# A change to a kernel

A Trainium2 kernel in raw Bass for eight cores. Each change is traced through the code before it is run; then its result is given, and at the end why.

## The inputs

From the reference program:

~~~python
kernel_name = 'mk_adaln_d1_jaxref_r8_4d2b70'
~~~

The reference program's inputs, by name, type and shape, before any split over the cores:

~~~text
L0_attn_x: float32 [8, 512, 128]
L0_attn_Wqkv: float32 [384, 128]
L0_attn_Wg: float32 [16, 128]
L0_attn_bg: float32 [16]
L0_attn_Wb: float32 [16, 128]
L0_attn_bb: float32 [16]
L0_attn_Wout: float32 [128, 128]
L0_ffn_norm1_w: float32 [128]
L0_ffn_norm2_w: float32 [128]
L0_ffn_wq: float32 [128, 128]
L0_ffn_wk: float32 [128, 128]
L0_ffn_wv: float32 [128, 128]
L0_ffn_wo: float32 [128, 128]
L0_ffn_router_w: float32 [128, 8]
L0_ffn_sh_gate: float32 [128, 256]
L0_ffn_sh_up: float32 [128, 256]
L0_ffn_sh_down: float32 [256, 128]
L0_ffn_e_gate: float32 [8, 128, 256]
L0_ffn_e_up: float32 [8, 128, 256]
L0_ffn_e_down: float32 [8, 256, 128]
L0_c: float32 [8, 128]
L0_wmod: float32 [128, 768]
~~~

## The kernel

This version passes the check below. Parts that the changes do not touch are left out, as marked.

~~~python
from contextlib import ExitStack
import concourse.bass as bass
from concourse import mybir
F32 = mybir.dt.float32
BF16 = mybir.dt.bfloat16
F32R = mybir.dt.float32r
ALU = mybir.AluOpType
ACT = mybir.ActivationFunctionType
AX = mybir.AxisListType.X
AXY = mybir.AxisListType.XY
P = 128
def adaln_block(nc, x, c, wmod, w_in, w_out, biases, w_attn, w_rout, norms, w_experts, out):
    T, D = x.shape
    H = (w_in.shape[1] - 3 * D) // 2
    DH = D // H
    NT = T // P
    E = w_rout.shape[1]
    FF = w_experts.shape[2] // 3
    NF = FF // P
    NE = E + 1
    LN_EPS, RMS_EPS, L2_EPS = 1e-5, 1e-6, 1e-12
    SCALE = float(DH) ** -0.5
    assert D == P and NT * P == T
    NSEG = P // H
    L = T // NSEG
    C = DH
    N = L // C
    R = 2 * DH
    HALF = N // 2
    PAIRED = 3
    PAIRED0 = 2
    WARM_START = 10
    WARM_H = 4
    WARM_TRANSFERS = 7
    WARM_SCORES = 1
    WARM_NORM = 4
    RHS_AT = 2
    NO = 4
    QPART = (0, 0, 0, 1, 1, 2)
    KPART = (0, 1, 2, 0, 1, 0)
    ROWS = DH * len(QPART)
    MROWS = 3
    NP = H // 2
    HT, TPH = T // 2, NT // 2
    NU = 2 * TPH
    PLACED = 2
    GP = 3
    GC = DH + 1
    NM = NE * NF
    LAG = 10
    NA = 8
    NGU = 4
    FIRST_WEIGHED = (3, 5)
    WPARTS = 2
    rows_dram = nc.dram_tensor("score_rows", [2, NP - PLACED, 2, DH, len(QPART), T], BF16, kind="Internal").ap()
    comb_dram = nc.dram_tensor("combine_rows", [2, TPH * E, P], F32, kind="Internal").ap()
    top = ExitStack()
    with top:
        def sem(name):
            return top.enter_context(nc.semaphore(name))
        def sb(name, shape, dt=F32, stack=top):
            return stack.enter_context(nc.sbuf_tensor(name, shape, dt))
        psum = top.enter_context(nc.psum_tensor("psum", [P, 8, 512], F32))
        def bank(i):
            return psum[:, i, :]
        x_tok = sb("x_tok", [P, NT, D])
        rows = sb("rows", [P, 4, D])
        ident = sb("ident", [P, P])
# ... lines 69 to 89 left out
        gb_col = sb("gb_col", [P, 1])
# ... lines 91 to 160 left out
        with ExitStack() as gdn:
            def gb(name, shape, dt=F32):
                return sb(name, shape, dt, gdn)
# ... lines 164 to 172 left out
            PPS = sum(N * (C - j) * R for j in range(C))
# ... lines 174 to 201 left out
            TB = C * HALF * R * DH
# ... lines 203 to 207 left out
            SS, SD = (NSEG - 1) * DH * DH, (NSEG - 1) * D
# ... lines 209 to 223 left out
        def fb(name, shape, dt=F32):
            return sb(name, shape, dt, ffn)
# ... lines 226 to 237 left out
        rest = fb("rest", [P, 2, T])
        negm = fb("negm", [P, 2, TPH, 2])
        mrest = fb("mrest", [P, 2, 2, TPH, 2])
        NX = 4
        mrows = fb("mrows", [P, 2, HT], BF16)
        ex = fb("ex", [P, NX, 2, 2 * HT])
        cb_first = fb("cb_first", [P, E, TPH, P])
        after = ex[:, :, :, :].rearrange("p b k t -> p (b k t)")
        SL = max(NGU * HT, 2 * 2 * HT)
        sl = after[:, 0:NGU * HT].rearrange("p (b t) -> p b t", t=HT)
        cb = (cb_first, after[:, SL:SL + E * HT].rearrange("p (e t n) -> p e t n", e=E, n=P))
        hid = ks[:, :, :, :].rearrange("p g j t -> p (g j t)").bitcast(F32).rearrange("p (b t) -> p b t", t=HT)
        NH = hid.shape[1]
        ct = fb("ct", [P, 2, HT])
        rc = fb("rc", [P, TPH, 2 * GP])
        ctx = fb("ctx", [P, NT, D])
        ctxT = fb("ctxT", [P, T])
        x3 = fb("x3", [P, NT, D])
        h2T = fb("h2T", [P, T])
        rt = fb("rt", [P, 5, TPH, E])
        r1 = fb("r1", [P, 8, TPH])
        comb = fb("comb", [P, TPH, E])
        combT = fb("combT", [TPH * E, P])
        h2_hi = fb("h2_hi", [P, T], F32R)
        h2_lo = fb("h2_lo", [P, T], F32R)
        act_hi = fb("act_hi", [P, NA, HT], F32R)
        act_lo = fb("act_lo", [P, NA, HT], F32R)
        dT = fb("dT", [P, T])
        s_ao = sem("attention1_out")
# ... lines 267 to 286 left out
        s_ring = sem("ring_units")
# ... lines 288 to 296 left out
        s_pv = sem("weighted_values")
# ... lines 298 to 303 left out
        s_lgm = sem("logits_less_max")
        s_lge = sem("logits_exp")
        s_dd = sem("top_two_difference")
        s_de = sem("top_two_exp")
        s_cm = sem("combine_weights")
        s_cmT = sem("combT_out")
        s_cst = sem("combine_stored")
        s_cld = [[sem(f"combine_spread{h}_{i}") for i in range(4)] for h in range(2)]
        s_gu = sem("gate_and_up_products")
        s_sl = sem("silu")
        s_whi = sem("expert_weights_high")
        s_wlo = sem("expert_weights_low")
        s_h2hi = sem("h2_high")
        s_h2lo = sem("h2_low")
        s_prod = sem("silu_times_up")
        s_wtd = sem("expert_hidden_weighted")
# ... lines 320 to 322 left out
        s_dn = sem("expert_down")
        s_dT = sem("dT_out")
        s_fin = sem("block_out")
        s_st = sem("stored")
        s_normw = sem("norm_weights_scaled")
        NWA, NWF = 3, 3
        turns = [(h, p) for h in range(2) for p in range(NP)]
        NW = len(turns)
# ... lines 331 to 337 left out
        TAIL = (("context_rows", 1, 3), ("output_projection", 6, 4), ("residual", 6, 4), ("rms", 7, 6),
# ... lines 339 to 343 left out
        LAST_SLOT = max(at for _, at, _ in TAIL)
        FIRST_TAIL = (NP + 2) * NU + 4
        def tail_at(h, slot):
            return [(kind, h, 0) for kind, *at in TAIL if at[h] == slot]
        def attention_window(w):
            steps = []
            for i in range(NU):
                steps += tail_at(0, w * NU + i - FIRST_TAIL)
                if w + 1 < PLACED and i in (0, 2):
                    steps.append(("place_q" if i == 0 else "place_k", w + 1, 0))
                if i % 2 == 0 and 0 <= w - 3 < NW:
                    steps.append(("values", w - 3, i // 2))
                    if i == 2 and w - 3 == groups[group_of[w - 3]][-1]:
                        steps.append(("weighted", group_of[w - 3], 0))
                if i % 2 == 1 and 0 <= w - 2 < NW:
                    steps.append(("shifted", w - 2, i // 2))
                if i == 2 and 0 <= w - 1 < NW:
                    steps += [("split", w - 1, 0), ("maxima", w - 1, 0)]
                    if w >= 2 and w - 2 < WPARTS * NE:
                        steps.append(("weights_low", (w - 2) // WPARTS, (w - 2) % WPARTS))
                    steps.append(("beside", w - 1, 0))
                if i == 3 and 0 <= w - 3 < NW and w - 3 == groups[group_of[w - 3]][-1]:
                    steps.append(("context", group_of[w - 3], 0))
                if i == 2 and w % WPARTS == 1 and w // WPARTS < NE:
                    steps.append(("weights_high", w // WPARTS, 0))
                if w < NW:
                    steps.append(("scores", w, i))
            return steps
        def expert_steps():
            last = NW - 1
            steps = [("values", last, 0)]
            for slot in range((NW + 2) * NU - FIRST_TAIL, LAST_SLOT + 1):
                steps += tail_at(0, slot)
            steps += [("gate_up", 0, 0), ("values", last, 1), ("weighted", len(groups) - 1, 0), ("silu", 0, 0), ("gate_up", 1, 0), ("silu", 1, 0)]
            weighed = hidden = 0
            for u in range(2 * NM + LAG):
                if 2 <= u < 2 * NM:
                    steps += [("gate_up", u, 0), ("silu", u, 0)]
                if u == 2:
                    steps.append(("context", len(groups) - 1, 0))
                steps += tail_at(1, u)
                for h in range(2):
                    late = u - h * NM - FIRST_WEIGHED[h] + 1
                    limit = min(h * NM + NF + max(2 * late, 0), (h + 1) * NM, u)
                    while h * NM <= weighed < limit:
                        if weighed % NM >= NF:
                            steps.append(("weigh", weighed, 0))
                        weighed += 1
                while hidden < min(u - 1, max(weighed - (u < 2 * NM), NF)):
                    steps.append(("hidden", hidden, 0))
                    hidden += 1
                if u >= LAG:
                    steps.append(("down", u - LAG, 0))
                if u - LAG == NM + 1:
                    steps.append(("down_out", 0, 0))
                if u - LAG == NM + 9:
                    steps.append(("block_out", 0, 0))
            return steps + [("down_out", 1, 0), ("block_out", 1, 0)]
        order = [("place_q", 0, 0), ("place_k", 0, 0)]
        for w in range(NW + 2):
            order += attention_window(w)
        left = [step for e in range(NE) for step in [("weights_high", e, 0)] + [("weights_low", e, i) for i in range(WPARTS)] if step not in order]
        order += left
        order += expert_steps()
        readers = {"place_q": (s_rel_act, "place_q"), "place_k": (s_rel_act, "place_k"), "maxima": (s_rel_act, "maxima"),
                   "scores": (s_rel_dve, "scores"), "context": (s_rel_dve, "context"),
                   "context_rows": (s_rel_act, "context_rows"), "output_projection": (s_rel_dve, "residual"),
                   "h2_rows": (s_rel_act, "h2_rows"), "logits": (s_rel_dve, "best_logit"),
                   "combine_rows": (s_rel_dve, "combine_out"), "block_out": (s_rel_dve, "block_out")}
        second_down = ("down", NM, 0)
        ring = [u for u in order if u[0] in readers or u == second_down]
        place_of = {u: i for i, u in enumerate(ring)}
        def released(u):
            reader, kind = readers[u[0]]
            until = order.index((kind, u[1], u[2])) + 1
            kinds = [k for r, k in readers.values() if r is reader]
            return reader, sum(1 + (s[0] == "place_k" and s[1] > 0) for s in order[:until] if s[0] in kinds)
        def ring_bank(u):
            return bank(place_of[u] % 3)
        def tiles(h):
            return range(h * TPH, (h + 1) * TPH)
        def half_of(h):
            return slice(h * HT, (h + 1) * HT)
        block = top.enter_context(nc.Block())
        @block.sync
        def _(sp):
            sp.dma_start(x_tok[:, :, :], x.rearrange("(t p) d -> p t d", p=P)).then_inc(s_x, 16)
            sp.dma_start(w_in_sb[:, :], w_in).then_inc(s_w, 16)
            sp.dma_start(bias_sb[:, :], biases).then_inc(s_w, 16)
            sp.dma_start(w_out_sb[:, :], w_out).then_inc(s_w, 16)
            sp.dma_start(w_attn_sb[:, :, :], w_attn).then_inc(s_wf, 16)
            sp.dma_start(w_rout_sb[:, :], w_rout).then_inc(s_wf, 16)
            sp.dma_start(norm_w[:, :], norms).then_inc(s_wf, 16)
            sp.wait_ge(s_oT, 1)
            for e in range(2):
                sp.dma_start(w_raw[:, e, :], w_experts[:, e, :]).then_inc(s_we[e], 16)
            def store(i, first, n, part, broadcast, ready, value):
                sp.wait_ge(ready, value)
                src = parts[PLACED * 2 * DH:P, i, part:part + 1, :] if broadcast else parts[PLACED * 2 * DH:P, i, part:part + n, :]
                if broadcast and n > 1:
                    src = src.broadcast_to([P - PLACED * 2 * DH, n, T])
                dst = rows_dram[i].rearrange("p g d r t -> (p g d) r t")
                sp.dma_start(dst[:, first:first + n, :], src).then_inc(s_stored[i], 16)
            store(0, 0, 3, 0, True, s_p1, 1)
            store(1, 5, 1, 0, True, s_p1, 2)
            store(0, 3, 2, 1, True, s_p2, 1)
            store(1, 3, 2, 0, False, s_p2, 2)
            store(0, 5, 1, 2, True, s_p3[0], 1)
            store(1, 0, 3, 0, False, s_p3[1], 1)
            sp.wait_ge(s_rows_set, 1)
            for i in range(2):
                sp.wait_ge(s_stored[i], 16 * 3)
                for g in range(2):
                    dst = (ks[:, g] if i else qs)[64 * g:64 * g + ROWS, PLACED:NP, :]
                    sp.dma_start(dst, rows_dram[i, :, g].rearrange("p d r t -> (d r) p t")).then_inc(s_spread[i], 16)
            for e in range(2, NE):
                sp.wait_ge(s_wlo, WPARTS * (e - 1))
                sp.dma_start(w_raw[:, e % 2, :], w_experts[:, e, :]).then_inc(s_we[e % 2], 16)
            for h in range(2):
                sp.wait_ge(s_cmT, h + 1)
                sp.dma_start(comb_dram[h], combT[:, :]).then_inc(s_cst, 16)
                sp.wait_ge(s_cst, 16 * (h + 1))
                if h:
                    sp.wait_ge(s_pv, 2 * NW)
                spread = comb_dram[h].rearrange("(t e) n -> e t n", e=E)
                per = E // 4
                for e in range(E):
                    sp.dma_start(cb[h][:, e], spread[e].partition_broadcast(P)).then_inc(s_cld[h][e // per], 16)
            for tt in range(NT):
                sp.wait_ge(s_fin, tt + 1)
                sp.dma_start(out[tt * P:(tt + 1) * P, :], x_tok[:, tt, :]).then_inc(s_st, 16)
            sp.wait_ge(s_st, 16 * NT)
            sp.wait_ge(s_cst, 32)
        @block.gpsimd
        def _(pool):
            done = [0]
            def link(ins):
                done[0] += 1
                ins.then_inc(s_pch, 1)
                pool.wait_ge(s_pch, done[0])
# ... lines 484 to 493 left out
            pool.wait_ge(s_const, 4 + E)
            def root(s_from, value, src, small, dst, s_to):
                n = dst.shape[1]
                pool.wait_ge(s_from, value)
                link(pool.tensor_tensor(above[:, 0:n], src, eps_wide[:, small, 0:n], ALU.add))
                pool.tensor_tensor(dst, above[:, 0:n], minus_half[:, 0:n], ALU.pow).then_inc(s_to, 1)
# ... lines 500 to 544 left out
            for i in range(PAIRED):
                pool.wait_ge(s_tb, C + 2 * i + 2)
                pool.tensor_tensor(tb[:, 1, 2 * i], tb[:, 1, 2 * i], tb[:, 1, 2 * i + 1], ALU.add).then_inc(s_tb_pairs, 1)
            link(pool.memset(v_ext[:, :, :, :], 0.0))
            for j in range(GP):
# ... lines 550 to 552 left out
            for n in range(1, N - 1):
# ... lines 554 to 557 left out
                pool.tensor_tensor(oprod[:, n % NO], py[:, n, :, DH:R].unsqueeze(2).broadcast_to([P, C, R, DH]),
                                   sh[:, n].unsqueeze(1).broadcast_to([P, C, R, DH]), ALU.mult).then_inc(s_op, 1)
            pool.wait_ge(s_pps, 2)
            link(pool.memset(qs[:, PLACED:NP, :], 0.0))
            for g in range(2):
                own, other = slice(64 * g, 64 * (g + 1)), slice(64 * (1 - g), 64 * (2 - g))
                link(pool.memset(ks[own, g, PLACED:NP, :], 1.0))
                link(pool.memset(ks[other, g, :, :], 0.0))
            pool.sem_inc(s_rows_set, 1)
            root(s_var2, NT, mv[:, :, 1], 0, rstd[:, :], s_rstd2)
            root(s_rms, NT, sums[:, :], 1, rstd_f[:, :], s_rmss)
            def split_maxima(w):
                pool.wait_ge(*released(("scores", w, NU - 1)))
                if w >= 2:
                    pool.wait_ge(s_ring, place_of[("maxima", w - 2, 0)] + 1)
                hi, mid, lo = (mpad[:, w % 2].rearrange("p t (g c) -> p t g c", g=2)[:, :, :, ROWS + i] for i in range(MROWS))
                m, a, b = negm[:, w % 2], mrest[:, w % 2, 0], mrest[:, w % 2, 1]
                link(pool.tensor_copy(hi, m))
                link(pool.tensor_tensor(a, m, hi, ALU.subtract))
                link(pool.tensor_copy(mid, a))
                pool.tensor_tensor(lo, a, mid, ALU.subtract).then_inc(s_mpart, 1)
            def maxima_beside(w):
                h, p = turns[w]
                pool.wait_ge(*released(("maxima", w, 0)))
                if p >= PLACED:
                    pool.wait_ge(s_spread[0], 32)
                pool.tensor_tensor(qs[:, p, half_of(h)], mrows[:, w % 2, :], qs[:, p, half_of(h)], ALU.add).then_inc(s_beside, 1)
            def weights_low(e, i):
                pool.wait_ge(s_whi, e + 1)
                piece = slice(i * 3 * FF // WPARTS, (i + 1) * 3 * FF // WPARTS)
                pool.tensor_tensor(w_lo[:, e, piece], w_raw[:, e % 2, piece], w_hi[:, e, piece], ALU.subtract).then_inc(s_wlo, 1)
            def hidden_low(u):
                pool.wait_ge(s_ahi, u + 1)
                pool.tensor_tensor(act_lo[:, u % NA, :], hid[:, u % NH, :], act_hi[:, u % NA, :], ALU.subtract).then_inc(s_alo, 1)
            for kind, a, b in order:
                if kind == "split":
# ... lines 594 to 612 left out
        def _(act):
# ... lines 614 to 660 left out
            def by_token_out(turn, g):
                act.wait_ge(s_t1, turn + 1)
                dst = tok16[:, g // 2, :, :, 4 * (g % 2):4 * (g % 2) + 4].rearrange("t s h r -> t r (s h)")
                act.activation(dst, psum[0:L, g, :].rearrange("t (r c) -> t r c", r=4), ACT.Copy).then_inc(s_tok, 1)
# ... lines 665 to 690 left out
            def placed_q(p):
                u = ("place_q", p, 0)
                act.wait_ge(s_ring, place_of[u] + 1)
                act.activation(qs[:, p, :], ring_bank(u), ACT.Copy).then_inc(s_rel_act, 1)
            def placed_k(p):
                u = ("place_k", p, 0)
                act.wait_ge(s_ring, place_of[u] + 1)
                for g in range(1 if p == 0 else 2):
                    own = slice(64 * g, 64 * (g + 1))
                    act.activation(ks[own, g, p, :], ring_bank(u)[own], ACT.Identity, bias=ones_rows[own, 0:1]).then_inc(s_rel_act, 1)
            def maxima_out(w):
                u = ("maxima", w, 0)
                act.wait_ge(s_ring, place_of[u] + 1)
                if w >= 2:
                    act.wait_ge(s_beside, w - 1)
                act.activation(mrows[:, w % 2, :], ring_bank(u)[:, 0:HT], ACT.Copy).then_inc(s_rel_act, 1)
            def exponentials(n):
                act.wait_ge(s_x2, n + 1)
                if n >= NX:
                    act.wait_ge(s_pv, n - NX + 1)
                act.activation(ex[:, n % NX], psum[:, 3 + 2 * (n % 2):5 + 2 * (n % 2), :], ACT.Exp, scale=SCALE).then_inc(s_ex, 1)
            def weighted(g):
                if g == len(groups) - 1:
                    act.activation(pause[:, :], eps_wide[:, 0, 0:1], ACT.Silu)
                act.wait_ge(s_pv, 2 * groups[g][-1] + 2)
                if g >= 2:
                    act.wait_ge(s_ring, place_of[("context", g - 2, 0)] + 1)
                act.activation(ct[:, g % 2, :], bank(7)[:, 0:HT], ACT.Copy).then_inc(s_ct, 1)
            def weights_high(e):
                act.wait_ge(s_we[e % 2], 16 * (e // 2 + 1))
                act.activation(w_hi[:, e, :], w_raw[:, e % 2, :], ACT.Copy).then_inc(s_whi, 1)
            def context_rows_out(h):
                u = ("context_rows", h, 0)
                act.wait_ge(s_ring, place_of[u] + 1)
                act.activation(ctxT[:, half_of(h)], ring_bank(u)[:, 0:HT], ACT.Copy).then_inc(s_rel_act, 1)
            def squares(h):
                for tt in tiles(h):
                    act.wait_ge(s_x3, tt + 1)
                    act.activation(t512[:, tt, :], x3[:, tt, :], ACT.Square, accum_out=sums[:, tt:tt + 1]).then_inc(s_rms2, 1)
            def h2_rows_out(h):
                u = ("h2_rows", h, 0)
                act.wait_ge(s_ring, place_of[u] + 1)
                act.activation(h2T[:, half_of(h)], ring_bank(u)[:, 0:HT], ACT.Copy, scale=norm_w[:, 1:2]).then_inc(s_rel_act, 1)
                act.wait_ge(*released(u))
                act.activation(h2_hi[:, half_of(h)], h2T[:, half_of(h)], ACT.Copy).then_inc(s_h2hi, 1)
            def silu(u):
                act.wait_ge(s_gu, u + 1)
                act.activation(sl[:, u % NGU, :], bank(3 + u % NGU)[:, 0:HT], ACT.Silu).then_inc(s_sl, 1)
            def hidden_high(u):
                if u % NM < NF:
                    act.wait_ge(s_prod, u + 1)
                else:
                    act.wait_ge(s_wtd, u + 1 - (u // NM + 1) * NF)
                if u >= NA:
                    act.wait_ge(s_dn, u - NA + 1)
                act.activation(act_hi[:, u % NA, :], hid[:, u % NH, :], ACT.Copy).then_inc(s_ahi, 1)
            for kind, a, b in order:
# ... lines 748 to 765 left out
                elif kind == "logits_exp":
                    act.wait_ge(s_lgm, a + 1)
                    act.activation(rt[:, 1], rt[:, 0], ACT.Exp).then_inc(s_lge, 1)
                elif kind == "difference_exp" and a == 0:
                    act.wait_ge(s_dd, 1)
                    act.activation(r1[:, 5, :], r1[:, 4, :], ACT.Exp).then_inc(s_de, 1)
                elif kind == "silu":
                    silu(a)
                elif kind == "hidden":
                    hidden_high(a)
                elif kind == "down_out":
                    act.wait_ge(s_dn, (a + 1) * NM)
                    src = ring_bank(second_down) if a else bank(7)
                    act.activation(dT[:, half_of(a)], src[:, 0:HT], ACT.Copy, scale=gb_col[:, 0:1]).then_inc(s_dT, 1)
        @block.vector
        def _(dve):
            count = [0]
            def link(ins):
                count[0] += 1
                ins.then_inc(s_vch, 1)
                dve.wait_ge(s_vch, count[0])
# ... lines 787 to 799 left out
            link(dve.tensor_copy(gb_col[:, :], bank(1)[:, 2:3]))
            dve.tensor_scalar(scale_shift[:, 1:2], bank(1)[:, 1:2], 1.0, None, ALU.add).then_inc(s_cols, 1)
            dve.wait_ge(s_rstd, 1)
            dve.wait_ge(s_var, NT)
# ... lines 804 to 835 left out
            def decay(k):
                link(dve.tensor_tensor(flat[:, :, k * C:C * C:C + 1], flat[:, :, (k - 1) * C:(C - 1) * C:C + 1], a[:, :, k:C], ALU.mult))
# ... lines 838 to 912 left out
            def row_of(j):
                return rows[:, j, :].unsqueeze(1).broadcast_to([P, NT, D])
# ... lines 915 to 942 left out
            def values_out(j):
                for tt in range(NT):
                    pairs = v_ext[:, tt].rearrange("p (j g) c -> p j g c", g=2)[:, j:NP:GP, :, GC * j:GC * j + DH]
                    dve.tensor_copy(pairs, bank(5).rearrange("p (t j g d) -> p t j g d", t=NT, g=2, d=DH)[:, tt, j:NP:GP]).then_inc(s_v, 1)
# ... lines 947 to 954 left out
            def row_maximum(w, i):
                u = ("scores", w, i)
                dve.wait_ge(s_ring, place_of[u] + 1)
                if i == 0 and w >= 2:
                    dve.wait_ge(s_mpart, w - 1)
                dve.tensor_reduce(negm[:, w % 2, i // 2, i % 2:i % 2 + 1], ring_bank(u), AX, ALU.max, negate=True).then_inc(s_rel_dve, 1)
            def context(g):
                u = ("context", g, 0)
                h, first = turns[groups[g][0]]
                n = 2 * len(groups[g])
                dve.wait_ge(s_ring, place_of[u] + 1)
                got = ring_bank(u)[:, 0:TPH * 2 * GP * GC].rearrange("p (t h c) -> p t h c", t=TPH, c=GC)[:, :, 0:n]
                link(dve.reciprocal(rc[:, :, 0:n], got[:, :, :, DH]))
                mine = ctx[:, h * TPH:(h + 1) * TPH, 2 * first * DH:(2 * first + n) * DH]
                link(dve.tensor_tensor(mine.rearrange("p t (h d) -> p t h d", d=DH),
                                       got[:, :, :, 0:DH], rc[:, :, 0:n].unsqueeze(3).broadcast_to([P, TPH, n, DH]), ALU.mult))
                dve.sem_inc(s_rel_dve, 1)
                dve.sem_inc(s_ctx, 1)
            def residual(h):
                u = ("output_projection", h, 0)
                dve.wait_ge(s_ring, place_of[u] + 1)
                for tt in tiles(h):
                    at = tt % TPH * D
                    dve.tensor_tensor(x3[:, tt, :], xf[:, tt, :], ring_bank(u)[:, at:at + D], ALU.add).then_inc(s_x3, 1)
                dve.wait_ge(s_x3, (h + 1) * TPH)
                dve.sem_inc(s_rel_dve, 1)
            def rms_scale(h):
                dve.wait_ge(s_rms2s, h + 1)
                for tt in tiles(h):
                    dve.tensor_scalar(xr[:, tt, :], x3[:, tt, :], rstd_f[:, tt:tt + 1], None, ALU.mult).then_inc(s_xr2, 1)
            def h2_rest(h):
                dve.wait_ge(s_h2hi, h + 1)
                dve.tensor_tensor(h2_lo[:, half_of(h)], h2T[:, half_of(h)], h2_hi[:, half_of(h)], ALU.subtract).then_inc(s_h2lo, 1)
            def wide(i):
                return r1[:, i, :].unsqueeze(2).broadcast_to([P, TPH, E])
            def best_logit(h):
                u = ("logits", h, 0)
                dve.wait_ge(s_ring, place_of[u] + 1)
                lg = ring_bank(u)[:, 0:TPH * E].rearrange("p (t e) -> p t e", t=TPH)
                link(dve.tensor_reduce(r1[:, 1, :], lg, AX, ALU.max))
                link(dve.tensor_tensor(rt[:, 0], lg, wide(1), ALU.subtract))
                dve.sem_inc(s_rel_dve, 1)
                dve.sem_inc(s_lgm, 1)
            def first_of(pick):
                link(dve.tensor_reduce(r1[:, 1, :], pick, AX, ALU.max))
                link(dve.tensor_tensor(pick, pick, wide(1), ALU.is_equal))
            def find_first():
                link(dve.scalar_tensor_tensor(rt[:, 2], rt[:, 0], 0.0, rank[:, :, :], ALU.is_ge, ALU.mult))
                first_of(rt[:, 2])
            def find_second():
                link(dve.scalar_tensor_tensor(rt[:, 3], rt[:, 2], -3e38, rt[:, 0], ALU.mult, ALU.add))
                link(dve.tensor_reduce(r1[:, 3, :], rt[:, 3], AX, ALU.max))
                link(dve.tensor_tensor(rt[:, 4], rt[:, 3], wide(3), ALU.is_equal))
                link(dve.tensor_tensor(rt[:, 4], rt[:, 4], rank[:, :, :], ALU.mult))
                first_of(rt[:, 4])
            def difference(h):
                dve.wait_ge(s_lge, h + 1)
                link(dve.tensor_reduce(r1[:, 2, :], rt[:, 1], AX, ALU.add))
                link(dve.reciprocal(r1[:, 2, :], r1[:, 2, :]))
                link(dve.tensor_tensor(rt[:, 1], rt[:, 1], rt[:, 4], ALU.mult))
                link(dve.tensor_reduce(r1[:, 4, :], rt[:, 1], AX, ALU.add))
                link(dve.scalar_tensor_tensor(r1[:, 4, :], r1[:, 4, :], 1.0, r1[:, 2, :], ALU.subtract, ALU.mult))
                dve.sem_inc(s_dd, 1)
            def shares(h):
                dve.wait_ge(s_de, h + 1)
                link(dve.tensor_scalar(r1[:, 6, :], r1[:, 5, :], 1.0, None, ALU.add))
                link(dve.reciprocal(r1[:, 6, :], r1[:, 6, :]))
                link(dve.tensor_tensor(r1[:, 7, :], r1[:, 5, :], r1[:, 6, :], ALU.mult))
            def combine():
                link(dve.tensor_tensor(rt[:, 2], rt[:, 2], wide(6), ALU.mult))
                link(dve.tensor_tensor(rt[:, 4], rt[:, 4], wide(7), ALU.mult))
                link(dve.tensor_tensor(comb[:, :, :], rt[:, 2], rt[:, 4], ALU.add))
                dve.sem_inc(s_cm, 1)
            def combine_out(h):
                u = ("combine_rows", h, 0)
                dve.wait_ge(s_ring, place_of[u] + 1)
                if h:
                    dve.wait_ge(s_cst, 16)
                link(dve.tensor_copy(combT[:, :], ring_bank(u)[0:TPH * E, 0:P]))
                dve.sem_inc(s_rel_dve, 1)
                dve.sem_inc(s_cmT, 1)
            def product(u):
                dve.wait_ge(s_sl, u + 1)
                if u >= NH:
                    dve.wait_ge(s_alo, u - NH + 1)
                dve.tensor_tensor(hid[:, u % NH, :], bank(3 + u % NGU)[:, HT:2 * HT], sl[:, u % NGU, :], ALU.mult).then_inc(s_prod, 1)
            def weigh(u):
                h, e = u // NM, u % NM // NF - 1
                if u % NF == 0 and e % (E // 4) == 0:
                    dve.wait_ge(s_cld[h][e // (E // 4)], 16 * (E // 4))
                dve.wait_ge(s_prod, u + 1)
                dve.tensor_tensor(hid[:, u % NH, :], hid[:, u % NH, :], cb[h][:, e].rearrange("p t n -> p (t n)"), ALU.mult).then_inc(s_wtd, 1)
            def block_out(h):
                u = ("block_out", h, 0)
                dve.wait_ge(s_y0, h + 1)
                dve.wait_ge(s_ring, place_of[u] + 1)
                for tt in tiles(h):
                    at = tt % TPH * P
                    dve.tensor_tensor(x_tok[:, tt, :], x_tok[:, tt, :], ring_bank(u)[:, at:at + P], ALU.add).then_inc(s_fin, 1)
            for kind, a, b in order:
                if kind == "scores":
# ... lines 1056 to 1085 left out
        def _(pe):
            def keep_warm(n, dst, rhs):
                for _ in range(n):
                    pe.matmul(dst, ident[:, :], rhs, start=True, stop=True)
# ... lines 1090 to 1112 left out
            def lanes_of(b, comp):
                for d in range(DH):
                    src = qkv[:, comp].rearrange("p s (h d) -> p d (s h)", d=DH)[:, d, :]
                    last = pe.transpose(bank(b)[:, d * L:(d + 1) * L], src, ident[0:L, 0:L])
                last.then_inc(s_lanes, 1)
# ... lines 1118 to 1148 left out
            def output_factors(f):
                half = slice(f * HALF, (f + 1) * HALF)
                dst = bank(2 + f).rearrange("p (n i r) -> p n i r", n=HALF, r=R)
                for j in range(C):
                    pe.wait_ge(s_pp, j + 1)
                    pe.matmul(dst[:, :, j:C, :], ident[:, :], pp[j][:, half], start=(j == 0), stop=False, skip_group_check=True)
                pe.wait_ge(s_qg, 1)
                pe.matmul(dst[:, :, :, DH:R], ident[:, :], qg[:, half], start=False, stop=True, skip_group_check=True).then_inc(s_pps, 1)
# ... lines 1157 to 1219 left out
            def by_token(b, lhsT, rhs, n=D):
                for tt in range(NT):
                    last = pe.matmul(bank(b)[:, tt * n:(tt + 1) * n], lhsT[:, tt * P:(tt + 1) * P], rhs, start=(tt == 0), stop=True, skip_group_check=True)
                return last
            pe.wait_ge(s_oT, 1)
            for tt in range(NT):
                dst = bank(4 + tt // 2)[:, tt % 2 * D:(tt % 2 + 1) * D]
                pe.matmul(dst, oT[:, tt * P:(tt + 1) * P], w_out_sb[:, :], start=False, stop=True, skip_group_check=True).then_inc(s_ao, 1)
            pe.wait_ge(s_var2, NT)
            keep_warm(WARM_NORM, bank(2), oT[:, :])
# ... lines 1230 to 1233 left out
            pe.wait_ge(s_hTf, 1)
            pe.wait_ge(s_hTf_dve, 1)
            for i in range(2):
                pe.matmul(bank(3 + i), w_attn_sb[:, i, :], hTf[:, :], start=True, stop=True).then_inc(s_qk, 1)
            by_token(5, hTf, w_attn_sb[:, 2, :]).then_inc(s_vp, 1)
            def take(u):
                i = place_of[u]
                if i >= 3:
                    pe.wait_ge(*released(ring[i - 3]))
                return ring_bank(u)
            def placement(kind, p):
                i = 0 if kind == "place_q" else 1
                dst = take((kind, p, 0))
                pe.wait_ge(s_p3[i], 1)
                pe.wait_ge(s_place, 1 + GP + 2 * len(QPART))
                for part in range(3):
                    last = pe.matmul(dst, place[:, i, part, p, :], parts[:, i, part, :], start=(part == 0), stop=(part == 2))
                last.then_inc(s_ring, 1)
            def scores(w, i):
                h, p = turns[w]
# ... lines 1254 to 1257 left out
                if i == 0 and p < PLACED:
                    pe.wait_ge(*released(("place_k", p, 0)))
                elif i == 0:
                    for loaded in s_spread:
# ... lines 1262 to 1264 left out
                tt, g = h * TPH + i // 2, i % 2
                pe.matmul(dst, qs[:, p, tt * P:(tt + 1) * P], ks[:, g, p, :], start=True, stop=True).then_inc(s_ring, 1)
            def maxima(w):
                dst = take(("maxima", w, 0))
                pe.wait_ge(s_mpart, w + 1)
                for tt in range(TPH):
                    last = pe.matmul(dst[:, tt * P:(tt + 1) * P], mpad[:, w % 2, tt, :], ident_bf[:, :], start=(tt == 0), stop=True, skip_group_check=True)
                last.then_inc(s_ring, 1)
# ... lines 1273 to 1287 left out
            def values(w, j):
                p = turns[w][1]
                n, g_turns = 2 * w + j, groups[group_of[w]]
                first, final = n == 2 * g_turns[0], n == 2 * g_turns[-1] + 1
                pe.wait_ge(s_ex, n + 1)
                if first and group_of[w]:
                    pe.wait_ge(s_ct, group_of[w])
                for i in range(2):
                    for g in range(2):
                        at = 32 * (2 * i + g)
                        last = pe.matmul(bank(7)[at:at + 32, 0:HT], v_ext[:, 2 * j + i, 2 * p + g, :], ex[:, n % NX, i, half_of(g)],
                                         start=first, stop=final, tile_position=(0, at))
                last.then_inc(s_pv, 1)
            def contexts(g):
                dst = take(("context", g, 0))
                pe.wait_ge(s_ct, g + 1)
                n = 2 * GP * GC
                for tt in range(TPH):
                    last = pe.matmul(dst[:, tt * n:(tt + 1) * n], ct[:, g % 2, tt * P:(tt + 1) * P], gather[:, :, :, :].rearrange("p j g c -> p (j g c)"),
                                     start=(tt == 0), stop=True, skip_group_check=True)
                last.then_inc(s_ring, 1)
            def transposed(u, src, h):
                dst = take(u)
                for i, tt in enumerate(tiles(h)):
                    last = pe.transpose(dst[:, i * P:(i + 1) * P], src[:, tt, :], ident[:, :])
                last.then_inc(s_ring, 1)
            def projected(u, lhsT, rhs, h, n):
                dst = take(u)
                for i, tt in enumerate(tiles(h)):
                    last = pe.matmul(dst[:, i * n:(i + 1) * n], lhsT[:, tt * P:(tt + 1) * P], rhs, start=(i == 0), stop=True, skip_group_check=True)
                last.then_inc(s_ring, 1)
            def exactly(dst, w, rhs_hi, rhs_lo, start, stop):
                e, columns = w
                pe.matmul(dst, w_hi[:, e, columns], rhs_hi, start=start, stop=False, skip_group_check=True)
                pe.matmul(dst, w_lo[:, e, columns], rhs_hi, start=False, stop=False, skip_group_check=True)
                return pe.matmul(dst, w_hi[:, e, columns], rhs_lo, start=False, stop=stop, skip_group_check=True)
            def weights(u, which):
                at = which * FF + u % NF * P
                return u % NM // NF, slice(at, at + P)
            def gate_up(u):
                h = u // NM
                if u % NM == 0:
                    pe.wait_ge(s_h2lo, h + 1)
                if u < NM and u % NF == 0:
                    pe.wait_ge(s_wlo, WPARTS * (u // NF + 1))
                if u >= NGU:
                    pe.wait_ge(s_prod, u - NGU + 1)
                else:
                    pe.wait_ge(s_ex, 2 * NW - 1 + u // 2)
                dst = bank(3 + u % NGU)
                exactly(dst[:, 0:HT], weights(u, 0), h2_hi[:, half_of(h)], h2_lo[:, half_of(h)], True, True)
                exactly(dst[:, HT:2 * HT], weights(u, 1), h2_hi[:, half_of(h)], h2_lo[:, half_of(h)], True, True).then_inc(s_gu, 1)
            def down(u):
                if u == 0:
                    pe.wait_ge(s_ct, len(groups))
                dst = take(second_down) if u == NM else ring_bank(second_down) if u > NM else bank(7)
                pe.wait_ge(s_alo, u + 1)
                exactly(dst[:, 0:HT], weights(u, 2), act_hi[:, u % NA, :], act_lo[:, u % NA, :], u % NM == 0, u % NM == NM - 1).then_inc(s_dn, 1)
                if u == NM:
                    pe.sem_inc(s_ring, 1)
            for kind, a, b in order:
                u = (kind, a, b)
                if kind in ("place_q", "place_k"):
                    placement(kind, a)
                elif kind == "scores":
                    scores(a, b)
# ... lines 1354 to 1364 left out
                elif kind == "output_projection":
                    pe.wait_ge(*released(("context_rows", a, 0)))
                    projected(u, ctxT, w_attn_sb[:, 3, :], a, D)
                elif kind == "h2_rows":
                    pe.wait_ge(s_xr2, (a + 1) * TPH)
                    transposed(u, xr, a)
                elif kind == "logits":
                    pe.wait_ge(*released(("h2_rows", a, 0)))
                    projected(u, h2T, w_rout_sb[:, :], a, E)
                elif kind == "combine_rows":
                    pe.wait_ge(s_cm, a + 1)
                    pe.transpose(take(u)[0:TPH * E, 0:P], comb[:, :, :].rearrange("p t e -> p (t e)"), ident[:, :]).then_inc(s_ring, 1)
                elif kind == "gate_up":
                    gate_up(a)
                elif kind == "down":
                    down(a)
                elif kind == "block_out":
                    pe.wait_ge(s_dT, a + 1)
                    dst = take(u)
                    for i, tt in enumerate(tiles(a)):
                        last = pe.transpose(dst[:, i * P:(i + 1) * P], dT[:, tt * P:(tt + 1) * P], ident[:, :])
                    last.then_inc(s_ring, 1)
NCORES = 8
def build(nc, shapes):
    args = [nc.dram_tensor(name, shape, F32, kind="ExternalInput").ap() for name, shape in shapes]
    out = nc.dram_tensor("out", shapes[0][1], F32, kind="ExternalOutput").ap()
    adaln_block(nc, *args, out)
def kernel(L0_attn_x, L0_attn_Wqkv, L0_attn_Wg, L0_attn_bg, L0_attn_Wb, L0_attn_bb, L0_attn_Wout,
# ... lines 1393 to 1397 left out
    def arr(a):
        return np.ascontiguousarray(a)
    x = arr(L0_attn_x)
    D = x.shape[2]
    H = L0_attn_Wg.shape[0]
    w_in = arr(np.concatenate([arr(L0_attn_Wqkv), arr(L0_attn_Wg), arr(L0_attn_Wb)], axis=0).T)
    biases = arr(np.tile(np.stack([arr(L0_attn_bg), arr(L0_attn_bb)], axis=1), (P // H, 1)))
# ... lines 1405 to 1421 left out
~~~

## The check

Each version is built for the chip and then run in the instruction-level simulator with its race detector on. The run must end, and the outputs must be finite and agree with the reference within bounds. A version can fail by a data race, a semaphore race, a deadlock, NaN or inf, wrong values, a read of memory that it has not written, or a refusal by the build. The simulator fills memory that was never written with NaN and refuses most reads of bytes that still belong to an earlier tile.

## Change 1, to the kernel above

~~~diff
--- before.py
+++ after.py
@@ -50,10 +50,11 @@
     LAG = 10
     NA = 8
     NGU = 4
-    FIRST_WEIGHED = (3, 5)
+    FIRST_WEIGHED = (3, 3)
+    EP = 2
+    NSPREAD = E // EP
     WPARTS = 2
     rows_dram = nc.dram_tensor("score_rows", [2, NP - PLACED, 2, DH, len(QPART), T], BF16, kind="Internal").ap()
-    comb_dram = nc.dram_tensor("combine_rows", [2, TPH * E, P], F32, kind="Internal").ap()
     top = ExitStack()
     with top:
         def sem(name):
@@ -241,11 +242,8 @@
         NX = 4
         mrows = fb("mrows", [P, 2, HT], BF16)
         ex = fb("ex", [P, NX, 2, 2 * HT])
-        cb_first = fb("cb_first", [P, E, TPH, P])
         after = ex[:, :, :, :].rearrange("p b k t -> p (b k t)")
-        SL = max(NGU * HT, 2 * 2 * HT)
         sl = after[:, 0:NGU * HT].rearrange("p (b t) -> p b t", t=HT)
-        cb = (cb_first, after[:, SL:SL + E * HT].rearrange("p (e t n) -> p e t n", e=E, n=P))
         hid = ks[:, :, :, :].rearrange("p g j t -> p (g j t)").bitcast(F32).rearrange("p (b t) -> p b t", t=HT)
         NH = hid.shape[1]
         ct = fb("ct", [P, 2, HT])
@@ -256,8 +254,9 @@
         h2T = fb("h2T", [P, T])
         rt = fb("rt", [P, 5, TPH, E])
         r1 = fb("r1", [P, 8, TPH])
-        comb = fb("comb", [P, TPH, E])
-        combT = fb("combT", [TPH * E, P])
+        comb = fb("comb", [P, TPH, 64])
+        combT = fb("combT", [64, HT], F32R)
+        pick = fb("pick", [64, E, P], F32R)
         h2_hi = fb("h2_hi", [P, T], F32R)
         h2_lo = fb("h2_lo", [P, T], F32R)
         act_hi = fb("act_hi", [P, NA, HT], F32R)
@@ -307,8 +306,7 @@
         s_de = sem("top_two_exp")
         s_cm = sem("combine_weights")
         s_cmT = sem("combT_out")
-        s_cst = sem("combine_stored")
-        s_cld = [[sem(f"combine_spread{h}_{i}") for i in range(4)] for h in range(2)]
+        s_pick = sem("expert_rows_picked")
         s_gu = sem("gate_and_up_products")
         s_sl = sem("silu")
         s_whi = sem("expert_weights_high")
@@ -369,19 +367,25 @@
                 if w < NW:
                     steps.append(("scores", w, i))
             return steps
-        def expert_steps():
+        def weighed_of(spread):
+            return spread // NSPREAD * NM + NF + (spread % NSPREAD + 1) * EP * NF if spread >= 0 else 0
+        def expert_steps(before):
             last = NW - 1
             steps = [("values", last, 0)]
             for slot in range((NW + 2) * NU - FIRST_TAIL, LAST_SLOT + 1):
                 steps += tail_at(0, slot)
             steps += [("gate_up", 0, 0), ("values", last, 1), ("weighted", len(groups) - 1, 0), ("silu", 0, 0), ("gate_up", 1, 0), ("silu", 1, 0)]
-            weighed = hidden = 0
+            weighed = hidden = spread = 0
             for u in range(2 * NM + LAG):
                 if 2 <= u < 2 * NM:
                     steps += [("gate_up", u, 0), ("silu", u, 0)]
                 if u == 2:
                     steps.append(("context", len(groups) - 1, 0))
                 steps += tail_at(1, u)
+                while spread < 2 * NSPREAD and ("combine_out", spread // NSPREAD, 0) in before + steps and \
+                        weighed >= weighed_of(spread - 2):
+                    steps.append(("spread", spread // NSPREAD, spread % NSPREAD))
+                    spread += 1
                 for h in range(2):
                     late = u - h * NM - FIRST_WEIGHED[h] + 1
                     limit = min(h * NM + NF + max(2 * late, 0), (h + 1) * NM, u)
@@ -394,7 +398,7 @@
                     hidden += 1
                 if u >= LAG:
                     steps.append(("down", u - LAG, 0))
-                if u - LAG == NM + 1:
+                if u - LAG == NM - 1:
                     steps.append(("down_out", 0, 0))
                 if u - LAG == NM + 9:
                     steps.append(("block_out", 0, 0))
@@ -404,22 +408,33 @@
             order += attention_window(w)
         left = [step for e in range(NE) for step in [("weights_high", e, 0)] + [("weights_low", e, i) for i in range(WPARTS)] if step not in order]
         order += left
-        order += expert_steps()
+        order += expert_steps(order)
         readers = {"place_q": (s_rel_act, "place_q"), "place_k": (s_rel_act, "place_k"), "maxima": (s_rel_act, "maxima"),
                    "scores": (s_rel_dve, "scores"), "context": (s_rel_dve, "context"),
                    "context_rows": (s_rel_act, "context_rows"), "output_projection": (s_rel_dve, "residual"),
                    "h2_rows": (s_rel_act, "h2_rows"), "logits": (s_rel_dve, "best_logit"),
                    "combine_rows": (s_rel_dve, "combine_out"), "block_out": (s_rel_dve, "block_out")}
-        second_down = ("down", NM, 0)
-        ring = [u for u in order if u[0] in readers or u == second_down]
+        ring = [u for u in order if u[0] in readers or u[0] == "spread"]
         place_of = {u: i for i, u in enumerate(ring)}
+        bank_of, last_in, before_in = {}, {}, {}
+        for u in ring:
+            spreading = any(s[0] == "spread" for s in bank_of)
+            if u[0] == "spread":
+                b = 1 + u[2] % 2
+            else:
+                b = 0 if spreading else place_of[u] % 3
+            bank_of[u], before_in[u], last_in[b] = b, last_in.get(b), u
         def released(u):
+            if u[0] == "spread":
+                return s_wtd, (u[1] * NSPREAD + u[2] + 1) * EP * NF
+            if u[0] == "block_out":
+                return s_fin, (u[1] + 1) * TPH
             reader, kind = readers[u[0]]
             until = order.index((kind, u[1], u[2])) + 1
             kinds = [k for r, k in readers.values() if r is reader]
             return reader, sum(1 + (s[0] == "place_k" and s[1] > 0) for s in order[:until] if s[0] in kinds)
         def ring_bank(u):
-            return bank(place_of[u] % 3)
+            return bank(bank_of[u])
         def tiles(h):
             return range(h * TPH, (h + 1) * TPH)
         def half_of(h):
@@ -459,21 +474,10 @@
             for e in range(2, NE):
                 sp.wait_ge(s_wlo, WPARTS * (e - 1))
                 sp.dma_start(w_raw[:, e % 2, :], w_experts[:, e, :]).then_inc(s_we[e % 2], 16)
-            for h in range(2):
-                sp.wait_ge(s_cmT, h + 1)
-                sp.dma_start(comb_dram[h], combT[:, :]).then_inc(s_cst, 16)
-                sp.wait_ge(s_cst, 16 * (h + 1))
-                if h:
-                    sp.wait_ge(s_pv, 2 * NW)
-                spread = comb_dram[h].rearrange("(t e) n -> e t n", e=E)
-                per = E // 4
-                for e in range(E):
-                    sp.dma_start(cb[h][:, e], spread[e].partition_broadcast(P)).then_inc(s_cld[h][e // per], 16)
             for tt in range(NT):
                 sp.wait_ge(s_fin, tt + 1)
                 sp.dma_start(out[tt * P:(tt + 1) * P, :], x_tok[:, tt, :]).then_inc(s_st, 16)
             sp.wait_ge(s_st, 16 * NT)
-            sp.wait_ge(s_cst, 32)
         @block.gpsimd
         def _(pool):
             done = [0]
@@ -564,6 +568,9 @@
                 link(pool.memset(ks[own, g, PLACED:NP, :], 1.0))
                 link(pool.memset(ks[other, g, :, :], 0.0))
             pool.sem_inc(s_rows_set, 1)
+            pool.memset(comb[:, :, :], 0.0).then_inc(s_pick, 1)
+            first, second = (ident[0:64, g * 32:g * 32 + E].unsqueeze(2).broadcast_to([64, E, P]) for g in range(2))
+            pool.tensor_tensor(pick[:, :, :], first, second, ALU.add).then_inc(s_pick, 1)
             root(s_var2, NT, mv[:, :, 1], 0, rstd[:, :], s_rstd2)
             root(s_rms, NT, sums[:, :], 1, rstd_f[:, :], s_rmss)
             def split_maxima(w):
@@ -775,8 +782,7 @@
                     hidden_high(a)
                 elif kind == "down_out":
                     act.wait_ge(s_dn, (a + 1) * NM)
-                    src = ring_bank(second_down) if a else bank(7)
-                    act.activation(dT[:, half_of(a)], src[:, 0:HT], ACT.Copy, scale=gb_col[:, 0:1]).then_inc(s_dT, 1)
+                    act.activation(dT[:, half_of(a)], bank(7)[:, 0:HT], ACT.Copy, scale=gb_col[:, 0:1]).then_inc(s_dT, 1)
         @block.vector
         def _(dve):
             count = [0]
@@ -1023,14 +1029,17 @@
             def combine():
                 link(dve.tensor_tensor(rt[:, 2], rt[:, 2], wide(6), ALU.mult))
                 link(dve.tensor_tensor(rt[:, 4], rt[:, 4], wide(7), ALU.mult))
-                link(dve.tensor_tensor(comb[:, :, :], rt[:, 2], rt[:, 4], ALU.add))
+                dve.wait_ge(s_pick, 2)
+                twice = (rt[:, i].unsqueeze(2).broadcast_to([P, TPH, 2, E]) for i in (2, 4))
+                link(dve.tensor_tensor(comb[:, :, :].rearrange("p t (g c) -> p t g c", g=2)[:, :, :, 0:E], *twice, ALU.add))
                 dve.sem_inc(s_cm, 1)
             def combine_out(h):
                 u = ("combine_rows", h, 0)
                 dve.wait_ge(s_ring, place_of[u] + 1)
                 if h:
-                    dve.wait_ge(s_cst, 16)
-                link(dve.tensor_copy(combT[:, :], ring_bank(u)[0:TPH * E, 0:P]))
+                    dve.wait_ge(s_ring, place_of[("spread", 0, NSPREAD - 1)] + 1)
+                link(dve.tensor_copy(combT[:, :], ring_bank(u)[0:64, 0:HT]))
+                link(dve.tensor_tensor(combT[32:64, :], ring_bank(u)[32:64, 0:HT], combT[32:64, :], ALU.subtract))
                 dve.sem_inc(s_rel_dve, 1)
                 dve.sem_inc(s_cmT, 1)
             def product(u):
@@ -1040,10 +1049,11 @@
                 dve.tensor_tensor(hid[:, u % NH, :], bank(3 + u % NGU)[:, HT:2 * HT], sl[:, u % NGU, :], ALU.mult).then_inc(s_prod, 1)
             def weigh(u):
                 h, e = u // NM, u % NM // NF - 1
-                if u % NF == 0 and e % (E // 4) == 0:
-                    dve.wait_ge(s_cld[h][e // (E // 4)], 16 * (E // 4))
+                spread = ("spread", h, e // EP)
+                if u % NF == 0 and e % EP == 0:
+                    dve.wait_ge(s_ring, place_of[spread] + 1)
                 dve.wait_ge(s_prod, u + 1)
-                dve.tensor_tensor(hid[:, u % NH, :], hid[:, u % NH, :], cb[h][:, e].rearrange("p t n -> p (t n)"), ALU.mult).then_inc(s_wtd, 1)
+                dve.tensor_tensor(hid[:, u % NH, :], hid[:, u % NH, :], ring_bank(spread)[:, half_of(e % EP)], ALU.mult).then_inc(s_wtd, 1)
             def block_out(h):
                 u = ("block_out", h, 0)
                 dve.wait_ge(s_y0, h + 1)
@@ -1237,9 +1247,8 @@
                 pe.matmul(bank(3 + i), w_attn_sb[:, i, :], hTf[:, :], start=True, stop=True).then_inc(s_qk, 1)
             by_token(5, hTf, w_attn_sb[:, 2, :]).then_inc(s_vp, 1)
             def take(u):
-                i = place_of[u]
-                if i >= 3:
-                    pe.wait_ge(*released(ring[i - 3]))
+                if before_in[u]:
+                    pe.wait_ge(*released(before_in[u]))
                 return ring_bank(u)
             def placement(kind, p):
                 i = 0 if kind == "place_q" else 1
@@ -1340,11 +1349,17 @@
             def down(u):
                 if u == 0:
                     pe.wait_ge(s_ct, len(groups))
-                dst = take(second_down) if u == NM else ring_bank(second_down) if u > NM else bank(7)
+                if u == NM:
+                    pe.wait_ge(s_dT, 1)
                 pe.wait_ge(s_alo, u + 1)
-                exactly(dst[:, 0:HT], weights(u, 2), act_hi[:, u % NA, :], act_lo[:, u % NA, :], u % NM == 0, u % NM == NM - 1).then_inc(s_dn, 1)
-                if u == NM:
-                    pe.sem_inc(s_ring, 1)
+                exactly(bank(7)[:, 0:HT], weights(u, 2), act_hi[:, u % NA, :], act_lo[:, u % NA, :], u % NM == 0, u % NM == NM - 1).then_inc(s_dn, 1)
+            def spread(h, i):
+                dst = take(("spread", h, i))
+                if i == 0:
+                    pe.wait_ge(s_cmT, h + 1)
+                for g in range(EP):
+                    last = pe.matmul(dst[:, half_of(g)], pick[:, EP * i + g, :], combT[:, :], start=True, stop=True, skip_group_check=True)
+                last.then_inc(s_ring, 1)
             for kind, a, b in order:
                 u = (kind, a, b)
                 if kind in ("place_q", "place_k"):
@@ -1373,7 +1388,12 @@
                     projected(u, h2T, w_rout_sb[:, :], a, E)
                 elif kind == "combine_rows":
                     pe.wait_ge(s_cm, a + 1)
-                    pe.transpose(take(u)[0:TPH * E, 0:P], comb[:, :, :].rearrange("p t e -> p (t e)"), ident[:, :]).then_inc(s_ring, 1)
+                    dst = take(u)
+                    for t in range(TPH):
+                        last = pe.transpose(dst[0:64, t * P:(t + 1) * P], comb[:, t, :], ident[:, :])
+                    last.then_inc(s_ring, 1)
+                elif kind == "spread":
+                    spread(a, b)
                 elif kind == "gate_up":
                     gate_up(a)
                 elif kind == "down":
~~~

### Trace

1. The diff, in order:
   - Constants: `FIRST_WEIGHED` becomes (3, 3). `EP`, `NSPREAD` are new. `comb_dram` goes.
   - SBUF: `cb_first` and `cb` go. `comb` becomes [P, TPH, 64], `combT` [64, HT] F32R, and `pick` [64, E, P] F32R is new.
   - Semaphores: `s_cst`, `s_cld` go and `s_pick` comes.
   - Schedule: "spread" steps are added, and `down_out` 0 moves to `u - LAG == NM - 1`.
   - PSUM: `bank_of`, `before_in` replace `place_of % 3`. Spreads use banks 1 and 2, later ring users bank 0.
   - SP: the store and broadcast of weights go.
   - Pool: `comb` memset and `pick` are added.
   - ACT: `down_out` always reads bank 7.
   - DVE: `combine`, `combine_out`, `weigh` are rewritten.
   - PE: `take`, `down`, `spread` and the combine transposes are changed.

2. Shapes. `values_out` views a bank as (t j g d), consistent with T = 512, NT = 4, HT = 256, TPH = 2. The old `after[:, SL:SL + E * HT]` and `E // 4` fit E = 8, giving NSPREAD = 4. `half_of(0)` is 0:256 and `half_of(1)` is 256:512, so `dst[:, half_of(g)]` fills one 512-column bank for EP = 2. Shapes agree.

3. Do the values come out right? `comb` holds each weight at columns e and 32+e of a token tile, and zeros elsewhere. The transposes place `comb[:, t, :]` at `dst[0:64, t*128:(t+1)*128]`. `combT` first takes the rounded copy, then rows 32:64 become the PSUM value minus that copy, the remainder. `pick[k, e, n]` is `ident[k, e] + ident[k, 32+e]`, one at k = e and at k = 32+e. The matmul therefore gives high plus remainder on all 128 partitions. `weigh` uses `spread = ("spread", h, e // EP)` and column half `e % EP`, matching `pick[:, EP * i + g, :]`. Values hold.

4. Are the operands legal? `weigh` reads `hid` from SBUF and one tensor from PSUM. The subtraction has one PSUM and one SBUF input, both from partition 32, with output at 32. Pool touches only SBUF. Both spread operands are F32R with 64 rows. The two `start=True` matmuls share a bank; the Trainium skill's page on PSUM says such a start clears bits, not data, and each column range is a single complete group. The second does not harm the first.

5. Are the new bytes initialised? The pool memset covers all of `comb`, and `pick` is fully written; each increments `s_pick`. DVE waits `s_pick` 2 before writing `comb`. PE reaches `pick` through `s_cmT`, which follows that wait on DVE. `s_pick` gets exactly two increments, so the wait admits no other mixture.

6. Is the reuse of `comb` and `combT` ordered? `combine_out(0)` waits `s_ring` past the transposes before DVE writes `comb` again. `combine_out(1)` waits `place_of[("spread", 0, NSPREAD - 1)] + 1`, so all readers of the first `combT` are complete. Both writes go through `link`, then `s_cmT` is incremented. Ordered.

7. Ring banks. Spreads (0,0) and (0,1) are emitted at u = 0 if `combine_out` 0 is already in `before + steps`; the h = 0 tail runs to `LAST_SLOT` first. They take banks 1 and 2, waiting through `before_in` on the former user. Spread (0,2) returns to bank 1 and waits `s_wtd >= EP * NF`, the end of experts 0 and 1. Spread (1,0) takes bank 1 after (0,2), at `3 * EP * NF`; (1,3) waits on (1,1), `6 * EP * NF`. `s_wtd` totals `2 * E * NF`, so the counts agree. No bank is written while DVE reads it.

8. The last context at u = 2 and the h = 1 tail use bank 0. `block_out` 0 follows the last tail user there, and `block_out` 1 waits `s_fin >= TPH`. `place_of` still counts `s_ring`: each ring entry gives one increment, and the removed second_down entry loses its `sem_inc` too. Closed.

9. Bank 7. The step list puts `down(NM-1)`, then `down_out` 0, then the next trip's `down(NM)`. ACT waits `s_dn` NM, and PE waits `s_dT` 1 before restarting. No cycle arises, and the accumulation restarts with `u % NM == 0`.

10. Can spreads deadlock? With NF = 2 as a trial value, NM = 18. Spread 2 needs `weighed >= 6`, spread 3 `>= 10`, spread 4 `>= 14`. `limit` is capped by u and advances about one per trip once it catches up, so each spread precedes its own weighs. Spread (0,3) is then listed near u = 11. If `combine_out` 1 came earlier, DVE would wait on it while its PE step waits on later weighs. With `FIRST_WEIGHED[1]` = 3, spread (1,0) must also precede u = NM + 3. The deciding `TAIL` slots are left out; the printed entries put h = 1 residual at 4 and rms at 6, with logits, top two, exponentials and combine still to follow. No cycle can be shown.

11. Does the early pool write hit a buffer still live? `comb` and `pick` come from `fb` after the `gdn` stack closes, so their addresses may once have served that stage. The new writes follow `pool.wait_ge(s_pps, 2)` but precede `s_var2`, while `oprod` may still be read. Offsets depend on omitted allocations, and whether they overlap cannot be shown. Later moved buffers such as `x3` and `h2T` are written after the attention input exists. Space shrinks: `cb_first` frees 8192 bytes, while `comb` adds 448, `combT` 512 and `pick` 4096.

12. Removed SP waits: the DMA traffic they protected is gone, and no remaining line names `s_cst` or `s_cld` in printed code. `s_fin` still guards the stores.

13. Forecast: arithmetic, bank reuse and counts close. The riskiest visible access is the PE rewrite of banks 1 and 2, closed by `return s_wtd, (u[1] * NSPREAD + u[2] + 1) * EP * NF`. Residual doubt lies in the early `comb`/`pick` placement (a race), then in the unseen tail slots (a deadlock). A pass is likelier than either.

Verdict before the run: it passes the check (chance of passing: 64 in 100).

### Result

The version passed the check. It also gave the right result on a Trainium2 chip.

## Why change 1 passed

A near version deadlocked:

~~~text
DeadlockException: Deadlock detected!
simulate(): machine quiescent with 11 timeline(s) still parked — deadlock:
  Core 0: PE is stuck at I-3274 (Matmult, kernel.py:1403): ring_released_dve (Sem200) is 76 and must be >= 77. Everything found on this core that adds to it has run; DVE I-1765 (EventSemaphore, just before kernel.py:1054) is the last in program order.
  Core 0: PL is stuck at I-3290 (EventSemaphore, just after kernel.py:596): barrier_Pool_Activation_PE_DVE_SP_gather (Sem96) is 1 and must be >= 4. PE I-3283 (Drain, just after kernel.py:1403) would add 1, but comes 3 instructions after I-3274, where PE is stuck; 2 more instructions would add to it.
[cut]
~~~

From that version to this one:

~~~diff
--- before.py
+++ after.py
@@ -428,4 +428,6 @@
             if u[0] == "spread":
                 return s_wtd, (u[1] * NSPREAD + u[2] + 1) * EP * NF
+            if u[0] == "block_out":
+                return s_fin, (u[1] + 1) * TPH
             reader, kind = readers[u[0]]
             until = order.index((kind, u[1], u[2])) + 1
~~~

The easiest break was the last use of bank 0. Once spreads hold banks 1 and 2, `b = 0 if spreading else place_of[u] % 3` sends both `block_out` entries to bank 0, so `take` of `block_out` 1 waits on `released` of `block_out` 0.

DVE's `block_out` increments only `s_fin` (`.then_inc(s_fin, 1)`), although `readers` maps it to `s_rel_dve`. The added `return s_fin, (u[1] + 1) * TPH` asks for 2 when `u[1]` is 0, and the two tiles of that half supply exactly 2.

The near version lacks these two lines. It fell through to `readers` and counted `block_out` 0 as one more `s_rel_dve` increment, which no instruction makes. Its message fits: PE stuck at I-3274, `ring_released_dve` at 76 and wanting 77, with everything that adds to it already run. The message does not name the step, but the two added lines change only what `take` of `block_out` 1 waits for, and with them the run ends, so I-3274 is a transpose of `block_out` 1.

In the kernel before the change, `take` waited on `ring[i - 3]`. The two `block_out` entries end that ring, so neither was ever a predecessor and the mapping's missing increment stayed harmless. The rule, that a wait needs increments that exist, comes from the code and the message.

The trace in hindsight. Step 8 decided it: "`block_out` 1 waits `s_fin >= TPH`". It did not say that the general path would have counted an `s_rel_dve` increment that DVE never makes, and step 13 put the riskiest place in banks 1 and 2 instead.

Step 10 used NF = 2 as a trial and left-out `TAIL` slots; its recounted thresholds 6, 10 and 14 hold for that trial, and the result settles that no cycle arises. Step 11 left the placement of `comb` and `pick` open because allocations are left out; the run with the race detector on settles that no race was reported there. E = 8 in step 2 is a fit; the input list prints it, in `L0_ffn_router_w: float32 [128, 8]`.

To carry over. When a change of bank assignment gives a ring entry a new predecessor, check that the predecessor's reader really increments the semaphore that the release rule counts, since an entry never waited on before may have none.
